# A change to a kernel

A Trainium2 kernel in raw Bass. Each change is traced through the code before it is run; then its result is given, and at the end why.

## The inputs

The reference program's inputs, by name, type and shape:

~~~text
x: float32 [8, 256, 256]
ctx_1024: float32 [8, 256, 256]
mask_BxS2_ff1: float32 [8, 256]
g_xattn: float32 [2]
g_ffn: float32 [2]
L0_ffn_Wg: float32 [256, 16]
L0_ffn_bg: float32 [16]
L0_ffn_W1: float32 [16, 256, 1024]
L0_ffn_b1: float32 [16, 1024]
L0_ffn_W2: float32 [16, 1024, 256]
L0_ffn_b2: float32 [16, 256]
L1_xattn_wq: float32 [256, 256]
L1_xattn_wk: float32 [256, 256]
L1_xattn_wv: float32 [256, 256]
L1_xattn_ln_gamma: float32 [256]
L1_xattn_ln_beta: float32 [256]
L1_xattn_dense_w: float32 [256, 256]
L1_xattn_dense_b: float32 [256]
L1_ffn_rn_g: float32 [256]
L1_ffn_rn_b: float32 [256]
L1_ffn_router_w: float32 [8, 256]
L1_ffn_router_b: float32 [8]
L1_ffn_ln_g: float32 [8, 256]
L1_ffn_ln_b: float32 [8, 256]
L1_ffn_w1: float32 [8, 256, 1024]
L1_ffn_b1: float32 [8, 1024]
L1_ffn_w2: float32 [8, 1024, 256]
L1_ffn_b2: float32 [8, 256]
~~~

## The kernel

This version passes the check below. Parts that the changes do not touch are left out, as marked.

~~~python
from contextlib import ExitStack
import numpy as np
import concourse.bass as bass
from concourse import mybir
F32, BF16, I32 = mybir.dt.float32, mybir.dt.bfloat16, mybir.dt.int32
ACT = mybir.ActivationFunctionType
ALU = mybir.AluOpType
AX = mybir.AxisListType
P = 128
B, S, D = 8, 256, 256
NT = B * S // P
H, DH = 16, 16
# ... lines 13 to 42 left out
def wait(e, sem, value):
    if not isinstance(value, int):
        e.wait_ge(sem, value)
        if e.engine in TICKS:
            e.sem_inc(TICKS[e.engine], 1)
    elif value > 0:
        e.wait_ge(sem, value)
# ... lines 50 to 62 left out
def attention(nc, top, a, K):
    x_sb, ctx_sb, gates, identf = K["x"], K["ctx"], K["gates"], K["identf"]
    next_dve, next_pool, _, _ = K["ln_b"]
    x, ctx_in, g_x, g_f = a["x"], a["ctx_1024"], a["g_xattn"], a["g_ffn"]
    with ExitStack() as ctx:
        sb = lambda n, s, d: ctx.enter_context(nc.sbuf_tensor("a_" + n, s, d))
        ps = lambda n, s, d: ctx.enter_context(nc.psum_tensor(n, s, d))
        sem = top
# ... lines 71 to 87 left out
        rz = sb("rz", [P, 2, 4], F32)
        on = sb("on", [P, 2, 4 * DH], F32)
# ... lines 90 to 98 left out
        s_cst, s_ones = sem("s_cst"), sem("s_ones")
# ... lines 100 to 165 left out
        def _(e):
# ... lines 167 to 205 left out
            def step(n):
# ... lines 207 to 238 left out
                if n.valid():
                    r = n.mod(4)
                    wait(e, s_pv, (n - 4).times(2, 3))
                    e.tensor_copy(v32[:, r, :, :, 0:DH],
                                  ctx_sb[:, bass.ds(n.tile(), 2), P * n.mod(2):P * n.mod(2) + P].rearrange(
# ... lines 244 to 257 left out
        def _(e):
            def normalise(n):
                wait(e, s_tt, (n - 2).times(1, 1))
                for c in range(2):
                    t = n.tile() + c
                    e.activation(qn[:, n.mod(2), c:c + 1, :], x_sb[:, bass.ds(t, 1), P * n.mod(2):P * n.mod(2) + P],
                                 ACT.Identity, bias=nmr[:, bass.ds(t, 1)], scale=rstd[:, bass.ds(t, 1)]).then_inc(s_qn, 1)
# ... lines 265 to 392 left out
        def _(e):
# ... lines 394 to 409 left out
            def pass1(n, h):
# ... lines 411 to 414 left out
                for c in range(2):
                    dst = S1[h % 2]
# ... lines 417 to 488 left out
    def __init__(self, e, sem, count=0):
        self.e, self.sem, self.count = e, sem, count
# ... lines 491 to 494 left out
FF = 1024
NJ = FF // P
E0, CAP = 16, P
E1 = 8
TOK = B * S
# ... lines 500 to 507 left out
GT = 4
def layer_norm_rows(sem, name, x_sb, tmp, twice=False, eps=1e-5, before=None):
# ... lines 510 to 512 left out
    order = [(g, 0) for g in range(groups)] if not twice else (
        [(0, 0)] + [v for g in range(1, groups) for v in ((g, 0), (g - 1, 1))] + [(groups - 1, 1)])
# ... lines 515 to 572 left out
    c(e.tensor_reduce(mx, lg, axis=AX.X, op=ALU.max))
# ... lines 574 to 577 left out
def keep_clock(e, bank, K, n):
    for _ in range(n):
        e.matmul(bank, K["onesb"][:], K["onesb"][:, 0:1].to_broadcast([P, bank.shape[1]]), start=True, stop=True)
# ... lines 581 to 588 left out
def expert_tiles(nc, sem, pre, K, tiles, rows_dram, y_dram, table, func, cols, load, load_small, side=None):
    w1, w2, s_w1, s_w2, ready = K["w1"], K["w2"], K["s_w1"], K["s_w2"], K["w_ready"]
    WR = len(s_w1)
    GR, YR = 8, 4
    AHEAD = GR - 2
    with ExitStack() as ctx:
        sb = lambda n, s, d: ctx.enter_context(nc.sbuf_tensor(pre + n, s, d))
        ps = lambda n, s, d: ctx.enter_context(nc.psum_tensor(pre + n, s, d))
        rows = sb("rows", [P, GR, D], F32)
# ... lines 598 to 604 left out
        T = [ps(f"T{i}", [P, 512], F32) for i in range(2)]
# ... lines 606 to 610 left out
        s_t, s_te, s_hp, s_h, s_d, s_y = (sem(pre + n) for n in ("t", "te", "hp", "h", "d", "y"))
# ... lines 612 to 746 left out
def top2_tiles(nc, sem, K, table, cols, load, load_small, out, s_gt):
    w1, w2, s_w1, s_w2, ready = K["w1"], K["w2"], K["s_w1"], K["s_w2"], K["w_ready"]
    WR, tiles = len(s_w1), SLOTS
    GR, YR = 8, 4
    AHEAD = GR - 2
    with ExitStack() as ctx:
        sb = lambda n, s: ctx.enter_context(nc.sbuf_tensor("e1_" + n, s, F32))
        ps = lambda n, s: ctx.enter_context(nc.psum_tensor("e1_" + n, s, F32))
        rows = sb("rows", [P, GR, D])
# ... lines 756 to 763 left out
        T = [ps(f"T{i}", [P, 512]) for i in range(2)]
# ... lines 765 to 769 left out
        s_t, s_te, s_hp, s_h, s_d, s_b, s_y, s_z = (sem("e1_" + n) for n in ("t", "te", "hp", "h", "d", "b", "y", "z"))
# ... lines 771 to 907 left out
    for dst, pattern, base, mul in ((place, [[1, P]], 0, 0), (part, [[0, NT]], 0, 1), (ttile, [[1, NT]], k * NT, 0)):
        e.iota(dst[:], pattern=pattern, base=base, channel_multiplier=mul, allow_small_or_imprecise_dtypes=True).then_inc(s, 1)
def store_rows(e, rows_dram, src, s_ln, s):
    for g in range(NT // GT):
        if s_ln is not None:
            e.wait_ge(s_ln, GT * g + GT)
        e.dma_start(rows_dram.rearrange("(t p) d -> p t d", p=P)[:, GT * g:GT * g + GT, :], src[:, GT * g:GT * g + GT, :]
                    ).then_inc(s, 16)
# ... lines 916 to 937 left out
def switch_layer(nc, sem, a, K):
    x_sb, gates = K["x"], K["gates"]
    with ExitStack() as ctx:
        sb = lambda n, s, d: ctx.enter_context(nc.sbuf_tensor("b_" + n, s, d))
# ... lines 942 to 944 left out
        s_par, s_b1, s_rt, s_sc, s_sd = (sem("b_" + n) for n in ("par", "b1", "rt", "sc", "scaled"))
        lin = K["lin"]
        lin.place(ctx, nc)
        with ExitStack() as c2:
            sb2 = lambda n, s, d: c2.enter_context(nc.sbuf_tensor("b_" + n, s, d))
            ps2 = lambda n, s, d: c2.enter_context(nc.psum_tensor("b_" + n, s, d))
# ... lines 951 to 953 left out
            xT = sb2("xT", [P, 4, 2, 2, P], F32)
            lg, w, iw, ex = (sb2(n, [P, NT, E0], F32) for n in ("lg", "w", "iw", "ex"))
# ... lines 956 to 963 left out
            TB = 2
            T = [ps2(f"T{i}", [P, 2, 2, P], F32) for i in range(TB)]
            turned = [ps2(f"CT{i}", [P, 512], F32)[:, 0:D] for i in range(2)]
            products = [ps2(f"KV{i}", [P, 512], F32)[:] for i in range(2)]
            L = ps2("L", [P, 512], F32)
            C = ps2("C", [P, 512], F32)
            Lv = L[:, 0:NT * E0].rearrange("p (t e) -> p t e", e=E0)
            Cv = C[:, 0:NT * E0].rearrange("p (t e) -> p t e", e=E0)
            ln_dve, _, ln_act, s_ln = K["ln_b"]
            xn = sb2("xn", [P, NT, D], F32)
            s_t, s_te, s_l, s_cn, s_ex, s_r2, s_io = (sem("b_" + n) for n in ("t", "te", "l", "cn", "ex", "r2", "io"))
            N_PAR, N_IO = 48, 4
            AT_OH, AT_EX = 6, 7
            with nc.Block() as block:
# ... lines 978 to 999 left out
                def _(e):
                    def logits(u):
                        e.wait_ge(s_te, u + 1)
                        for t in range(2):
                            for k in range(2):
                                i = e.matmul(Lv[:, 2 * u + t, :], xT[:, u % 4, t, k, :], wg[:, k, :], start=(k == 0), stop=(k == 1))
                        i.then_inc(s_l, 1)
                    lin.project(e, IN_FIRST, IN_ROUTING, turned, products)
                    e.wait_ge(s_par, 48)
                    for u in range(NT // 2):
# ... lines 1010 to 1014 left out
                        i.then_inc(s_t, 1)
# ... lines 1016 to 1020 left out
                    e.transpose(T[0][:, 0, 1, 0:ROWS], lin.crow[:], K["identf"][0:ROWS, 0:ROWS]).then_inc(s_b1, 1)
                    keep_clock(e, C[:], K, 12)
                    e.wait_ge(s_r2, AT_OH)
                    prefix_counts(e, Cv, oh, E0, K["tri"], K["onesb"]).then_inc(s_cn, 1)
                    lin.project(e, IN_ROUTING, IN_GAP, turned, products)
                    e.wait_ge(s_rt, 2)
                    e.wait_ge(s_sd, 2)
                    list_products(e, L[:, 256:256 + 3 * E0], ohp, rhs, True, True).then_inc(s_cn, 1)
                    keep_clock(e, C[:], K, 12)
                @block.scalar
                def _(e):
# ... lines 1032 to 1034 left out
                    e.activation(b1T[:], T[0][:, 0, 0, :], ACT.Copy).then_inc(s_b1, 1)
                    e.activation(lin.ccol[:], T[0][:, 0, 1, 0:ROWS], ACT.Copy).then_inc(s_b1, 1)
                    e.wait_ge(s_r2, AT_EX)
                    e.activation(ex[:], ex[:], ACT.Exp).then_inc(s_ex, 1)
                    copy = lambda o, i: e.activation(o, i, ACT.Copy)
                    lin.keep_turned(e, copy, IN_ROUTING, turned)
                    e.wait_ge(s_io, 4)
                    e.wait_ge(s_rt, 1)
# ... lines 1043 to 1045 left out
                def _(e):
                    ln_dve(e, 4)
                    lin.keep_vector(e, IN_FIRST, IN_ROUTING, turned, products, lin.value)
                    for u in range(NT // 2):
                        e.wait_ge(s_t, u + 1)
                        wait(e, s_l, u - 3)
                        e.tensor_copy(xT[:, u % 4], T[u % TB][:]).then_inc(s_te, 1)
                    e.wait_ge(s_l, NT // 2)
                    e.wait_ge(s_io, N_IO)
                    e.wait_ge(s_par, N_PAR)
# ... lines 1056 to 1062 left out
                    e.wait_ge(s_cn, 1)
# ... lines 1064 to 1069 left out
                    e.wait_ge(s_ex, 1)
# ... lines 1071 to 1073 left out
                    e.wait_ge(s_cn, 2)
# ... lines 1075 to 1078 left out
        def load_small(e, n, col, s_col, b2, s_b2):
            e.dma_start(col, b1T[:, bass.ds(n.times(NJ), NJ)]).then_inc(s_col, 16)
            e.dma_start(b2, a["L0_ffn_b2"][bass.ds(n.times(1), 1), :].to_broadcast([P, D])).then_inc(s_b2, 16)
        expert_tiles(nc, sem, "e0_", K, E0, K["rows"], K["y0"], table, ACT.Relu, NJ, load, load_small, side=lin)
def load_w0(e, a, n, second, dst, s):
# ... lines 1084 to 1087 left out
    e.dma_start(dst, src).then_inc(s, 16)
# ... lines 1089 to 1091 left out
class KeysValues:
    def __init__(self, a, sb, sem, K, rows):
        self.a, self.K, self.key = a, K, rows
# ... lines 1095 to 1122 left out
    def load_kv(self, e):
        half = lambda n: self.a["L1_xattn_" + n].rearrange("(k p) n -> p k n", p=P)
        e.dma_start(self.wkv[:, :, 0:D], half("wk")).then_inc(self.s_wkv, 16)
        e.dma_start(self.wkv[:, :, D:2 * D], half("wv")).then_inc(self.s_wkv, 16)
    def load(self, e):
        a, s = self.a, self.s_w
        half = lambda n: a["L1_xattn_" + n].rearrange("(k p) n -> p k n", p=P)
        row = lambda n: a["L1_xattn_" + n].rearrange("(o n) -> o n", o=1)
        e.dma_start(self.wq[:], half("wq")).then_inc(s, 16)
        e.dma_start(self.wd[:], half("dense_w")).then_inc(s, 16)
        e.dma_start(self.gam[:], row("ln_gamma").to_broadcast([P, D])).then_inc(s, 16)
        e.dma_start(self.bet[:], row("ln_beta").to_broadcast([P, D])).then_inc(s, 16)
# ... lines 1135 to 1139 left out
        sb = lambda n, s: ctx.enter_context(nc.sbuf_tensor("kv_" + n, s, F32))
# ... lines 1141 to 1144 left out
        self.mean, self.eps = sb("mean", [P, 6]), sb("eps", [P, 1])
    def unstage(self, e):
        e.memset(self.ones[:], 1.0 / D).then_inc(self.s_kg, 1)
        e.memset(self.eps[:], EPS_LN).then_inc(self.s_kg, 1)
# ... lines 1149 to 1205 left out
    def scalar(self, e, t):
        e.wait_ge(self.s_kb, 4 * t + 4)
        wait(e, self.s_kf, 5 * (t - 1))
        e.activation(self.rs[:, t % 2, :], self.mv[:, t % 2, :, 1], ACT.Sqrt, bias=self.eps[:]).then_inc(self.s_ks, 1)
# ... lines 1210 to 1223 left out
    def moments(self, e, t):
        r = t % 2
        e.wait_ge(self.s_kr, t + 1)
        for i, raw in enumerate((self.key[:, t, :], self.value(t))):
            e.bn_stats(self.st[:, r, i, :], raw).then_inc(self.s_kb, 1)
        e.wait_ge(self.s_kb, 4 * t + 2)
        for i in range(2):
            e.bn_aggr(self.mv[:, r, i, :], self.st[:, r, i, :]).then_inc(self.s_kb, 1)
    def complete(self, e, t):
        r = t % 2
        e.wait_ge(self.s_ks, t + 1)
        e.reciprocal(self.rs[:, r, :], self.rs[:, r, :]).then_inc(self.s_kf, 1)
        wait(e, self.s_kd, t - 1)
        for i, raw in enumerate((self.key[:, t, :], self.value(t))):
            e.scalar_tensor_tensor(self.tk[:, r, D * i:D * i + D], raw, self.mv[:, r, i, 0:1],
                                   self.gam[:], ALU.subtract, ALU.mult).then_inc(self.s_kf, 1)
        for i in range(2):
            e.wait_ge(self.s_kf, 5 * t + 2 + i)
            e.scalar_tensor_tensor(self.tk[:, r, D * i:D * i + D], self.tk[:, r, D * i:D * i + D], self.rs[:, r, i:i + 1],
                                   self.bet[:], ALU.mult, ALU.add).then_inc(self.s_kf, 1)
        e.wait_ge(self.s_kf, 5 * t + 4)
        e.tensor_scalar(self.key[:, t, :], self.tk[:, r, 0:D], 0.0, EPS_K, ALU.max, ALU.add).then_inc(self.s_kz, 1)
# ... lines 1246 to 1257 left out
    def pool(self, e, n):
# ... lines 1259 to 1262 left out
        if n < NT:
# ... lines 1264 to 1268 left out
            e.tensor_scalar(self.value(t), self.tk[:, t % 2, D:2 * D], em, None, ALU.mult).then_inc(self.s_kd, 1)
EPS_K, EPS_LN = 1e-6, 1e-6
HW = P + HU
ROWS = NT + 4
VW = D + 2
# ... lines 1274 to 1280 stand in the diff
        sb = lambda n, s, d=F32: ctx.enter_context(nc.sbuf_tensor("c_" + n, s, d))
        ps = lambda n: ctx.enter_context(nc.psum_tensor("c_" + n, [P, 512], F32))
        y0, s_y0 = lin.y0, lin.s_y0
# ... lines 1284 to 1286 left out
        xT = sb("xT", [P, 2, 2, P])
# ... lines 1288 to 1291 left out
        qT, qr = sb("qT", [P, 2, 2, P]), sb("qr", [P, 2, 2, P])
        zr = sb("zr", [P, 2, 2, HU])
        att, mixed = sb("att", [P, 4, D]), sb("mixed", [P, 4, D])
# ... lines 1295 to 1307 stand in the diff
        (s_cst, s_gb, s_db, s_kv, s_bd, s_ad, s_tx, s_xe, s_u, s_bn, s_rc, s_ap, s_qt, s_qe, s_rl, s_at, s_z, s_an, s_ot, s_oe,
         s_dd, s_d2, s_r2, s_dn, s_gm, s_x2) = (sem("c_" + n) for n in (
# ... lines 1310 to 1319 stand in the diff
                        e.dma_start(flat[b, :, P * (t % 2):P * (t % 2) + P, :].rearrange("h n d -> n h d"),
                                    att[:, t % 4, :].rearrange("p (h d) -> p h d", d=DH)).then_inc(s_fl[b % 2], 16)
                    e.wait_ge(s_fl[b % 2], 32 * (b // 2 + 1))
                    for t in (2 * b, 2 * b + 1):
                        wait(e, s_ot, t - 3)
# ... lines 1325 to 1330 stand in the diff
                c(e.memset(headm[:], 1.0))
                c(e.affine_select(out=headm[:], in_=headm[:], compare_op=ALU.is_ge, fill=0.0, base=0,
                                  pattern=[[-DH, HU]], channel_multiplier=1))
                c(e.affine_select(out=headm[:], in_=headm[:], compare_op=ALU.is_ge, fill=0.0, base=DH - 1,
                                  pattern=[[DH, HU]], channel_multiplier=-1))
                c(e.tensor_copy(mask[:, 0:P].rearrange("p (h d) -> p h d", d=DH),
                                headm[:].unsqueeze(2).to_broadcast([P, HU, DH])))
# ... lines 1338 to 1344 stand in the diff
                d(e.tensor_copy(dbt[:, 1, :], dbr[:]))
                d(e.tensor_tensor(dbt[:, 2, :], dbr[:], dbt[:, 1, :], ALU.subtract))
                assert d.count == 4
                e.wait_ge(s_gb, 2)
                def rectified(t):
# ... lines 1350 to 1352 left out
                    e.tensor_scalar(qr[:, r], qT[:, r], 0.0, EPS_K, ALU.max, ALU.add).then_inc(s_rl, 1)
                def scaled(t):
                    r = t % 2
                    e.wait_ge(s_dn, t + 1)
# ... lines 1357 to 1363 stand in the diff
                        scaled(i - LAG - 1)
            @block.tensor
            def _(e):
                def key_values(b):
                    wait(e, s_bd, 2 * (b - 1))
# ... lines 1369 to 1388 left out
                def turn_q(t):
                    e.wait_ge(s_ap, t + 1)
                    wait(e, s_qe, t)
                    for h in range(2):
                        i = e.transpose(QT[:, P * h:P * h + P], qh[:, t % 2, P * h:P * h + P], K["identf"][:])
                    i.then_inc(s_qt, 1)
# ... lines 1395 to 1400 stand in the diff
                    i.then_inc(s_at, 1)
                def turn_out(t):
                    e.wait_ge(s_mi[t % 4], 16 * (t // 4 + 1))
                    wait(e, s_oe, t)
                    for h in range(2):
                        i = e.transpose(OT[:, P * h:P * h + P], mixed[:, t % 4, P * h:P * h + P], K["identf"][:])
                    i.then_inc(s_ot, 1)
# ... lines 1408 to 1421 stand in the diff
                        attend(i - 4)
                    if 0 <= i - LAG < NT:
                        turn_out(i - LAG)
                    if 0 <= i - 3 < NT:
# ... lines 1426 to 1438 stand in the diff
                    e.activation(xT[:, t % 2].rearrange("p k t -> p (k t)"), TX[:, 0:D], ACT.Copy).then_inc(s_xe, 1)
                def apply(t):
                    e.wait_ge(s_rc, t + 1)
                    wait(e, s_qt, t - 1)
                    e.activation(qh[:, t % 2, :], U[t % 2], ACT.Copy, scale=rs[:, t % 2]).then_inc(s_ap, 1)
                def move_q(t):
                    e.wait_ge(s_qt, t + 1)
                    wait(e, s_rl, t - 1)
                    for h in range(2):
                        i = e.activation(qT[:, t % 2, h, :], QT[:, P * h:P * h + P], ACT.Identity,
                                         bias=lin.ccol[:, NT + 2 + h:NT + 3 + h], scale=lin.ccol[:, NT + h:NT + h + 1])
                    i.then_inc(s_qe, 1)
                def root(t):
                    e.wait_ge(s_vq, t + 1)
                    e.activation(rs[:, t % 2], rs[:, t % 2], ACT.Sqrt, bias=eps[:, 0:1]).then_inc(s_sq, 1)
                def root_out(t):
                    e.wait_ge(s_d2, 2 * t + 2)
                    e.activation(rs2[:, t % 2], mv2[:, t % 2, 1:2], ACT.Sqrt, bias=eps[:, 1:2]).then_inc(s_s2, 1)
                def move_out(t):
                    e.wait_ge(s_ot, t + 1)
                    wait(e, s_dd, t - 1)
                    e.activation(aT[:, t % 2].rearrange("p k t -> p (k t)"), OT[:, 0:D], ACT.Copy).then_inc(s_oe, 1)
                def apply_out(t):
# ... lines 1462 to 1467 stand in the diff
                    if 0 <= i - LAG - 1 < NT:
                        root_out(i - LAG - 1)
                    if 0 <= i - 2 < NT:
                        root(i - 2)
                    if 0 <= i - LAG < NT:
                        move_out(i - LAG)
                    if 0 <= i - 2 < NT:
                        apply(i - 2)
                    if 0 <= i - 3 < NT:
# ... lines 1477 to 1482 stand in the diff
                    e.wait_ge(s_kv, b + 1)
                    for h in range(2):
# ... lines 1485 to 1487 left out
                        e.tensor_scalar(bd[:, b, h, P:HW], mask[:, P:HW], z, None, ALU.mult).then_inc(s_bd, 1)
# ... lines 1489 to 1494 left out
                def measure_x(t):
                    e.wait_ge(s_ad, t + 1)
                    e.bn_stats(st[:, t % 4, 0, :], x_sb[:, t, :]).then_inc(s_bn, 1)
                def measure(t):
                    r = t % 2
                    e.wait_ge(s_u, t + 1)
                    e.bn_stats(st[:, t % 4, 1, :], U[r]).then_inc(s_bn, 1)
                    first = 4 * t + 1 + min(2, NT - t)
                    e.wait_ge(s_bn, first - 1)
                    e.bn_aggr(mvx[:, r, :], st[:, t % 4, 0, :]).then_inc(s_bn, 1)
                    e.wait_ge(s_bn, first)
                    e.bn_aggr(mvu[:, r, :], st[:, t % 4, 1, :]).then_inc(s_bn, 1)
                    e.wait_ge(s_bn, first + 2)
                    wait(e, s_ap, t - 1)
                    e.scalar_tensor_tensor(rs[:, r], mvx[:, r, 1:2], EPS_LN, mvu[:, r, 1:2], ALU.mult, ALU.add).then_inc(s_vq, 1)
                def inverse(t):
                    e.wait_ge(s_sq, t + 1)
                    e.reciprocal(rs[:, t % 2], rs[:, t % 2]).then_inc(s_rc, 1)
                def inverse_out(t):
                    e.wait_ge(s_s2, t + 1)
                    e.reciprocal(rs2[:, t % 2], rs2[:, t % 2]).then_inc(s_r2, 1)
                def divide(t):
# ... lines 1517 to 1520 left out
                    e.tensor_scalar(zr[:, r], AT[:, :, P:HW], EPS_K, None, ALU.add).then_inc(s_z, 1)
                    e.wait_ge(s_z, 2 * t + 1)
                    e.reciprocal(zr[:, r], zr[:, r]).then_inc(s_z, 1)
                    e.wait_ge(s_z, 2 * t + 2)
                    e.tensor_tensor(att[:, t % 4, :].rearrange("p (h g d) -> p h g d", h=2, d=DH),
                                    AT[:, :, 0:P].rearrange("p h (g d) -> p h g d", d=DH),
                                    zr[:, r].unsqueeze(3).to_broadcast([P, 2, HU, DH]), ALU.mult).then_inc(s_an, 1)
                def measure_out(t):
                    e.wait_ge(s_dd, t + 1)
                    e.bn_stats(st2[:, t % 2, :], DN[t % 2]).then_inc(s_d2, 1)
                    e.wait_ge(s_d2, 2 * t + 1)
                    e.bn_aggr(mv2[:, t % 2, :], st2[:, t % 2, :]).then_inc(s_d2, 1)
                def finish(t):
                    e.wait_ge(s_gm, 2 * t + 2)
# ... lines 1535 to 1544 stand in the diff
                        add_expert(i)
                    if i < NT:
                        measure_x(i)
                    if i < B:
# ... lines 1549 to 1551 left out
                    if 0 <= i - LAG - 1 < NT:
                        inverse_out(i - LAG - 1)
                    if 0 <= i - 4 < NT:
# ... lines 1555 to 1570 stand in the diff
            return e.value_load(etab[0:1, k, bass.ds(n.times(1), 1)], min_val=0, max_val=top)
        def load(e, n, second, dst, s, free):
            x, new = entry(e, n, 0, E1 - 1), entry(e, n, 1, 1)
# ... lines 1574 to 1578 left out
            e.dma_start(dst, src, **({} if n.reg is None and n.c < 2 else {"cond": new})).then_inc(s, 16)
        def load_small(e, n, col, s_col, b2, s_b2):
            x = entry(e, n, 0, E1 - 1)
            e.dma_start(col, par[:, bass.ds(x, 1), :]).then_inc(s_col, 16)
            e.dma_start(b2, a["L1_ffn_b2"][bass.ds(x, 1), :].to_broadcast([P, D])).then_inc(s_b2, 16)
# ... lines 1584 to 1594 stand in the diff
            asum = sb2("asum", [P, E1], BF16)
            t1 = sb2("t1", [P, 12, NT])
            gcat, gT = sb2("gcat", [P, 2, NT]), sb2("gT", [2 * NT, P])
            t8 = sb2("t8", [P, 6, E1])
            i8 = sb2("i8", [P, 2, E1], I32)
            HALF = (SLOTS + 1) // 2
            sf = sb2("sf", [P, 2 * HALF, E1])
            sg = sb2("sg", [P, SLOTS, E1])
            es = sb2("es", [P, 2, SLOTS])
            place = sb2("place", [P, P])
            part, ttile = sb2("part", [P, NT]), [sb2(f"ttile{i}", [P, NT]) for i in range(2)]
            si, sj = sb2("si", [P, 2, NT], I32), sb2("sj", [P, 2, NT], I32)
            s1, stl, spos = (sb2(n, [P, 2, NT]) for n in ("s1", "stl", "spos"))
            ohp = [sb2(f"ohp{i}", [P, NT, P], BF16) for i in range(2)]
# ... lines 1609 to 1642 stand in the diff
                           allow_small_or_imprecise_dtypes=True).then_inc(s_io, 1)
                    number_rows(e, place, part, ttile[0], 0, s_io)
                    e.iota(ttile[1][:], pattern=[[1, NT]], base=NT, channel_multiplier=0,
# ... lines 1646 to 1684 stand in the diff
                            e.wait_ge(s_sd[q], k + 1)
                        i = list_products(e, L[:, 256:256 + 3 * SLOTS], ohp[k], rhs[k], k == 0, k == 1)
# ... lines 1687 to 1700 stand in the diff
                    for k in range(2):
                        e.wait_ge(s_rt, k + 1)
                        list_scaled(e, rhs[k], part, None, s_sd[0])
                    e.wait_ge(s_gc, 1)
# ... lines 1705 to 1729 stand in the diff
                    c(e.tensor_tensor(both[:], oh[0], oh[1], ALU.add))
                    c(e.memset(one8, 1.0))
                    with nc.allow_low_precision("counts of at most 16"):
                        c(e.tensor_reduce(asum[:], both[:].rearrange("p t e -> p e t"), axis=AX.X, op=ALU.add))
                    assert c.count == AT_BOTH
                    c(e.tensor_tensor(dif, m2, m1, ALU.subtract))
# ... lines 1736 to 1741 stand in the diff
                    c(e.tensor_tensor_scan(endt, one8, tf, 0.0, ALU.mult, ALU.add))
                    c(e.tensor_tensor(base, endt, tf, ALU.subtract))
                    c(e.tensor_scalar(base, base, float(P), None, ALU.mult))
# ... lines 1745 to 1750 left out
                    e.tensor_copy(etab[:], es[:]).then_inc(s_et, 1)
# ... lines 1752 to 1766 left out
                    e.wait_ge(s_ex, 1)
# ... lines 1768 to 1772 left out
                    e.wait_ge(s_cn, 2)
# ... lines 1774 to 1776 left out
        top2_tiles(nc, sem, K, table, N_COL, load, load_small, out, s_gt)
# ... lines 1778 to 1797 left out
def program(nc, a, out):
    with ExitStack() as ctx:
        sb = lambda n, s, d: ctx.enter_context(nc.sbuf_tensor(n, s, d))
        sem = lambda n: ctx.enter_context(nc.semaphore(n))
        K = {"x": sb("x_sb", [P, NT + 2, D], F32), "ctx": sb("ctx_sb", [P, NT + 2, D], F32),
             "gates": sb("gates", [P, 8], F32)}
        for q in (mybir.EngineType.Pool, mybir.EngineType.SP):
            TICKS[q] = ctx.enter_context(nc.semaphore(f"tick_{len(TICKS)}"))
        K["identf"] = sb("identf", [P, P], F32)
# ... lines 1807 to 1813 left out
        K["rows"] = nc.dram_tensor("rows", [TOK, D], F32, kind="Internal").ap()
# ... lines 1815 to 1819 left out
        tmp = (sb("stats2", [P, NT, 6], F32), sb("mv2", [P, NT, 2], F32), sb("vare2", [P, NT], F32), K["ln"][3],
               sb("rstd2", [P, NT], F32), sb("nmr2", [P, NT], F32))
# ... lines 1822 to 1828 stand in the diff
            with Phase(nc) as phase:
                attention(nc, phase, a, K)
# ... lines 1831 to 1837 stand in the diff
         "L0_ffn_W2", "L0_ffn_b2", "L1_xattn_wq", "L1_xattn_wk", "L1_xattn_wv", "L1_xattn_ln_gamma",
         "L1_xattn_ln_beta", "L1_xattn_dense_w", "L1_xattn_dense_b", "L1_ffn_rn_g", "L1_ffn_rn_b",
         "L1_ffn_router_w", "L1_ffn_router_b", "L1_ffn_ln_g", "L1_ffn_ln_b", "L1_ffn_w1", "L1_ffn_b1",
# ... lines 1841 to 1851 left out
~~~

## The check

Each version is built for the chip and then run in the instruction-level simulator with its race detector on. The run must end, and the outputs must be finite and agree with the reference within bounds. A version can fail by a data race, a semaphore race, a deadlock, NaN or inf, wrong values, a read of memory that it has not written, or a refusal by the build. The simulator fills memory that was never written with NaN and refuses most reads of bytes that still belong to an earlier tile.

## Change 1, to the kernel above

~~~diff
--- before.py
+++ after.py
@@ -1274,7 +1274,10 @@
 LEAD = 2
 Y0_GROUPS = ((0, 2), (2, 6), (6, NT))
 VSLOTS = 17
-def linear_attention(nc, sem, a, K):
+N_COL = NJ + 4
+R_B1, R_G, R_B, R_W, R_RG, R_RB, R_END = 0, 64, 80, 96, 112, 114, 116
+EPS_Z = 1e-5
+def linear_attention(nc, sem, a, K, out):
     x_sb, gates, lin = K["x"], K["gates"], K["lin"]
     wq, wd, db, gam, bet = lin.wq, lin.wd, lin.db, lin.gam, lin.bet
     with ExitStack() as ctx:
@@ -1295,13 +1298,24 @@
         aT = sb("aT", [P, 2, 2, P])
         dn = sb("dn", [P, 2, D])
         st2, mv2, rs2 = sb("st2", [P, 2, 6]), sb("mv2", [P, 2, 2]), sb("rs2", [P, 2, 1])
-        eps = sb("eps", [P, 2])
+        eps = sb("eps", [P, 3])
+        top = K["top"]
+        raw, colT, rb = sb("raw", [R_END, P]), sb("colT", [P, R_END]), sb("rb", [P, E1])
+        onesq, wr, wb = sb("onesq", [P, P]), sb("wr", [P, 2, E1]), sb("wb", [P, 2, E1])
+        rbw = sb("rbw", [P, E1])
+        std, mvd, rd = sb("std", [P, NT, 6]), sb("mvd", [P, NT, 2]), sb("rd", [P, NT, 1])
+        z, zT = K["z"], sb("zT", [P, 4, 2, P])
         flat = nc.dram_tensor("c_flat", [B, H, S, DH], F32, kind="Internal").ap()
         TX, QT, OT, AT = (ps(n) for n in ("TX", "QT", "OT", "AT"))
+        params = AT[:, 0:R_END]
         AT = AT[:, 0:2 * HW].rearrange("p (h w) -> p h w", h=2)
         UB, DNB = ([ps(f"{n}{i}") for i in range(2)] for n in ("U", "DN"))
         U, DN = ([v[:, 0:D] for v in ring] for ring in (UB, DNB))
         banks = DNB
+        ZT, LG = [TX[:, 0:D], UB[1][:, 0:D]], UB[0][:, 0:NT * E1].rearrange("p (t e) -> p t e", e=E1)
+        s_raw, s_cl, s_wr, s_rbm, s_rb = (sem("c_" + n) for n in ("raw", "cl", "wr", "rbm", "rbw"))
+        s_ds, s_rz, s_zi, s_zz, s_zt, s_ze, s_lg, s_lge = (
+            sem("c_" + n) for n in ("ds", "rz", "zi", "zz", "zt", "ze", "lg", "lge"))
         s_fl = [sem(f"c_fl{i}") for i in range(2)]
         s_mi = [sem(f"c_mi{i}") for i in range(4)]
         s_vq, s_sq, s_s2 = sem("c_vq"), sem("c_sq"), sem("c_s2")
@@ -1310,10 +1324,21 @@
              "cst", "gb", "dbt", "kv", "bd", "ad", "tx", "xe", "u", "bn", "rc", "ap", "qt", "qe", "rl", "at", "z", "an", "ot", "oe",
              "dd", "d2", "r2", "dn", "gm", "x2"))
         LAG = 8
-        END = NT + LAG + 3
+        END = NT + LAG + 5
+        def tiles_at(i):
+            return [t for t in range(NT) if max(t + LAG + 3, NT + 1 + t // 2) == i]
         with nc.Block() as block:
             @block.sync
             def _(e):
+                half = lambda n: a["L1_ffn_" + n].rearrange("e (k i) -> (e k) i", i=P)
+                line = lambda n: a["L1_ffn_" + n].rearrange("(k i) -> k i", i=P)
+                e.dma_start(raw[R_B1:R_G, :], a["L1_ffn_b1"].rearrange("e (j i) -> (e j) i", i=P)).then_inc(s_raw, 16)
+                e.dma_start(raw[R_G:R_B, :], half("ln_g")).then_inc(s_raw, 16)
+                e.dma_start(raw[R_B:R_W, :], half("ln_b")).then_inc(s_raw, 16)
+                e.dma_start(raw[R_W:R_RG, :], half("router_w")).then_inc(s_raw, 16)
+                e.dma_start(raw[R_RG:R_RB, :], line("rn_g")).then_inc(s_raw, 16)
+                e.dma_start(raw[R_RB:R_END, :], line("rn_b")).then_inc(s_raw, 16)
+                e.dma_start(rb[:], a["L1_ffn_router_b"].rearrange("(o n) -> o n", o=1).to_broadcast([P, E1])).then_inc(s_raw, 16)
                 for b in range(B):
                     for t in (2 * b, 2 * b + 1):
                         e.wait_ge(s_an, t + 1)
@@ -1325,6 +1350,8 @@
                         e.dma_start(mixed[:, t % 4, :],
                                     flat[b].rearrange("h (r i) d -> (h r) (i d)", i=DH)[P * (t % 2):P * (t % 2) + P, :]
                                     ).then_inc(s_mi[t % 4], 16)
+                store_rows(e, out.rearrange("b s d -> (b s) d"), x_sb, s_x2, K["s_kept"])
+                store_rows(e, K["rows"], z, s_zz, K["s_kept"])
             @block.gpsimd
             def _(e):
                 c = Chain(e, s_cst)
@@ -1338,7 +1365,9 @@
                 c(e.tensor_copy(mask[:, P:HW], headm[:]))
                 c(e.memset(eps[:, 0:1], EPS_LN * 1e-5))
                 c(e.memset(eps[:, 1:2], EPS_LN))
-                assert c.count == 7
+                c(e.memset(eps[:, 2:3], EPS_Z * EPS_Z))
+                c(e.memset(onesq[:], 1.0))
+                assert c.count == 9
                 d = Chain(e, s_db)
                 d(e.tensor_copy(dbt[:, 0, :], db[:]))
                 d(e.tensor_tensor(dbr[:], db[:], dbt[:, 0, :], ALU.subtract))
@@ -1357,7 +1386,17 @@
                     e.tensor_tensor(dn[:, r], dn[:, r], gam[:], ALU.mult).then_inc(s_gm, 1)
                     e.wait_ge(s_gm, 2 * t + 1)
                     e.tensor_tensor(dn[:, r], dn[:, r], bet[:], ALU.add).then_inc(s_gm, 1)
+                def columns():
+                    e.wait_ge(s_cl, 2)
+                    for dst, r0, n in ((0, R_B1, NJ), (NJ, R_G, 2), (NJ + 2, R_B, 2)):
+                        e.tensor_copy(top["par"][:, :, dst:dst + n], colT[:, r0:r0 + n * E1].rearrange("p (e n) -> p e n", n=n))
+                    for k in range(2):
+                        for dst, r0 in ((wr, R_RG), (wb, R_RB)):
+                            i = e.tensor_scalar(dst[:, k, :], colT[:, R_W + k:R_RG:2], colT[:, r0 + k:r0 + k + 1], None, ALU.mult)
+                    i.then_inc(s_wr, 1)
                 for i in range(END):
+                    if i == 4:
+                        columns()
                     if 0 <= i - 3 < NT:
                         rectified(i - 3)
                     if 0 <= i - LAG - 1 < NT:
@@ -1395,6 +1434,7 @@
                 def attend(t):
                     e.wait_ge(s_rl, t + 1)
                     e.wait_ge(s_bd, 2 * (t // 2 + 1))
+                    e.wait_ge(s_cl, 2)
                     wait(e, s_an, t)
                     for h in range(2):
                         i = e.matmul(AT[:, h, :], qr[:, t % 2, h, :], bd[:, t // 2, h, :], start=True, stop=True)
@@ -1408,14 +1448,40 @@
                 def dense(t):
                     e.wait_ge(s_oe, t + 1)
                     wait(e, s_dn, t - 1)
+                    e.wait_ge(s_rb, 1)
                     e.wait_ge(s_bd, 2 * B)
                     for k in range(2):
                         e.matmul(DN[t % 2], aT[:, t % 2, k, :], wd[:, k, :], start=(k == 0), stop=False)
                     for j in range(3):
                         i = e.matmul(DN[t % 2], K["onesb"][0:1, :], dbt[0:1, j, :], start=False, stop=(j == 2))
                     i.then_inc(s_dd, 1)
+                def turn_params():
+                    e.wait_ge(s_raw, 16 * 7)
+                    e.transpose(params, raw[:], K["identf"][0:R_END, 0:R_END]).then_inc(s_cl, 1)
+                def router_bias():
+                    e.wait_ge(s_wr, 1)
+                    e.wait_ge(s_cst, 9)
+                    e.wait_ge(s_bd, 2 * (B - 1))
+                    for k in range(2):
+                        i = e.matmul(DNB[0][:, 0:E1], onesq[:], wb[:, k, :], start=(k == 0), stop=(k == 1))
+                    i.then_inc(s_rbm, 1)
+                def turn_z(t):
+                    e.wait_ge(s_zz, t + 1)
+                    wait(e, s_ze, t - 1)
+                    for k in range(2):
+                        i = e.transpose(ZT[t % 2][:, P * k:P * k + P], z[:, t, P * k:P * k + P], K["identf"][:])
+                    i.then_inc(s_zt, 1)
+                def logits(t):
+                    e.wait_ge(s_ze, t + 1)
+                    for k in range(2):
+                        i = e.matmul(LG[:, t, :], zT[:, t % 4, k, :], wr[:, k, :], start=(k == 0), stop=(k == 1))
+                    i.then_inc(s_lg, 1)
                 key_values(0)
                 for i in range(END):
+                    if i >= NT + LAG:
+                        keep_clock(e, QT[:], K, 2)
+                    if 0 <= i - LAG - 1 < NT:
+                        dense(i - LAG - 1)
                     if 0 <= i - 1 < NT:
                         turn_x(i - 1)
                     if 0 <= i - 4 < NT:
@@ -1426,13 +1492,19 @@
                         turn_q(i - 3)
                     if 0 <= i - 1 < NT:
                         queries(i - 1)
-                    if 0 <= i - LAG < NT:
-                        dense(i - LAG)
+                    if i == 2:
+                        turn_params()
+                    if i == 8:
+                        router_bias()
                     if i + 1 < B:
                         key_values(i + 1)
+                    for t in tiles_at(i - 2):
+                        logits(t)
+                    for t in tiles_at(i - 1):
+                        turn_z(t)
             @block.scalar
             def _(e):
-                e.wait_ge(s_cst, 7)
+                e.wait_ge(s_cst, 9)
                 def move_x(t):
                     e.wait_ge(s_tx, t + 1)
                     wait(e, s_u, t - 1)
@@ -1462,6 +1534,13 @@
                     e.wait_ge(s_r2, t + 1)
                     wait(e, s_x2, t - 1)
                     e.activation(dn[:, t % 2, :], DN[t % 2], ACT.Copy, scale=rs2[:, t % 2]).then_inc(s_dn, 1)
+                def root_z(t):
+                    e.wait_ge(s_ds, 2 * t + 2)
+                    e.activation(rd[:, t], mvd[:, t, 1:2], ACT.Sqrt, bias=eps[:, 2:3], scale=1.0 + EPS_Z).then_inc(s_rz, 1)
+                def move_z(t):
+                    e.wait_ge(s_zt, t + 1)
+                    wait(e, s_lg, t - 3)
+                    e.activation(zT[:, t % 4].rearrange("p k t -> p (k t)"), ZT[t % 2], ACT.Copy).then_inc(s_ze, 1)
                 for i in range(END):
                     if 0 <= i - 1 < NT:
                         move_x(i - 1)
@@ -1477,6 +1556,13 @@
                         move_q(i - 3)
                     if 0 <= i - LAG - 1 < NT:
                         apply_out(i - LAG - 1)
+                    if i == 2:
+                        e.wait_ge(s_cl, 1)
+                        e.activation(colT[:], params, ACT.Copy).then_inc(s_cl, 1)
+                    for t in tiles_at(i - 1):
+                        move_z(t)
+                    for t in tiles_at(i):
+                        root_z(t)
             @block.vector
             def _(e):
                 def block_diagonal(b):
@@ -1535,10 +1621,22 @@
                     e.tensor_tensor(x_sb[:, t, :], x_sb[:, t, :], dn[:, t % 2, :], ALU.add).then_inc(s_x2, 1)
                 for w in (gam, bet):
                     e.tensor_scalar(w[:], w[:], gates[:, 3:4], None, ALU.mult).then_inc(s_gb, 1)
+                def measure_z(t):
+                    e.wait_ge(s_x2, t + 1)
+                    e.bn_stats(std[:, t, :], x_sb[:, t, :]).then_inc(s_ds, 1)
+                    e.wait_ge(s_ds, 2 * t + 1)
+                    e.bn_aggr(mvd[:, t, :], std[:, t, :]).then_inc(s_ds, 1)
+                def normalise(t):
+                    e.wait_ge(s_rz, t + 1)
+                    e.reciprocal(rd[:, t], rd[:, t]).then_inc(s_zi, 1)
+                    e.wait_ge(s_zi, t + 1)
+                    e.tensor_scalar(z[:, t, :], x_sb[:, t, :], mvd[:, t, 0:1], rd[:, t], ALU.subtract, ALU.mult).then_inc(s_zz, 1)
                 e.wait_ge(s_cst, 5)
                 for i in range(END):
                     if 0 <= i - LAG - 1 < NT:
                         measure_out(i - LAG - 1)
+                    for t in tiles_at(i - 1):
+                        normalise(t)
                     if 0 <= i - 2 < NT:
                         measure(i - 2)
                     if i < NT:
@@ -1555,16 +1653,24 @@
                         divide(i - 4)
                     if 0 <= i - LAG - 2 < NT:
                         finish(i - LAG - 2)
+                    if i == 8:
+                        e.wait_ge(s_raw, 16 * 7)
+                        e.wait_ge(s_rbm, 1)
+                        e.tensor_tensor(rbw[:], DNB[0][:, 0:E1], rb[:], ALU.add).then_inc(s_rb, 1)
+                    for t in tiles_at(i):
+                        measure_z(t)
+                e.wait_ge(s_lg, NT)
+                e.wait_ge(s_rb, 1)
+                e.tensor_tensor(top["lg"][:], LG, rbw[:].unsqueeze(1).to_broadcast([P, NT, E1]), ALU.add).then_inc(s_lge, 1)
+                e.wait_ge(s_lge, 1)
 def top2_layer(nc, sem, a, K, out):
     x_sb, gates = K["x"], K["gates"]
-    N_COL = NJ + 4
-    R_B1, R_G, R_B, R_W, R_RG, R_RB, R_END = 0, 64, 80, 96, 112, 114, 116
+    par, lg = K["top"]["par"], K["top"]["lg"]
     with ExitStack() as ctx:
         sb = lambda n, s, d=F32: ctx.enter_context(nc.sbuf_tensor("d_" + n, s, d))
         table = sb("table", [P, SLOTS, 3], I32)
-        par = sb("par", [P, E1, N_COL])
         etab = sb("etab", [P, 2, SLOTS], I32)
-        s_par, s_rt, s_sc, s_et = sem("d_par"), sem("d_rt"), sem("d_sc"), sem("d_et")
+        s_rt, s_et = sem("d_rt"), sem("d_et")
         s_od, s_gc, s_gt = sem("d_od"), sem("d_gc"), sem("d_gt")
         s_sd = [sem("d_scaled_act"), sem("d_scaled_pool")]
         def entry(e, n, k, top):
@@ -1584,11 +1690,7 @@
         with ExitStack() as c2:
             sb2 = lambda n, s, d=F32: c2.enter_context(nc.sbuf_tensor("d_" + n, s, d))
             ps2 = lambda n, s, d=F32: c2.enter_context(nc.psum_tensor("d_" + n, s, d))
-            raw = sb2("raw", [R_END, P])
-            colT = sb2("colT", [P, R_END])
-            rb = sb2("rb", [P, E1])
-            xT = sb2("xT", [P, 4, 2, 2, P])
-            lg, w, iw, cb = (sb2(n, [P, NT, E1]) for n in ("lg", "w", "iw", "cb"))
+            w, iw, cb = (sb2(n, [P, NT, E1]) for n in ("w", "iw", "cb"))
             ohs, w2 = sb2("ohs", [P, 2, NT, E1]), sb2("w2", [P, 2, NT, E1])
             oh = [ohs[:, i] for i in range(2)]
             both = sb2("both", [P, NT, E1], BF16)
@@ -1609,34 +1711,21 @@
             rhs = [sb2(f"rhs{i}", [P, NT, 3, SLOTS], BF16) for i in range(2)]
             lf = sb2("lf", [P, 2, SLOTS])
             li = sb2("li", [P, SLOTS], I32)
-            T = [ps2(f"T{i}", [P, 2, 2, P]) for i in range(4)]
-            L, C, G = ps2("L", [P, 512]), ps2("C", [P, 512]), ps2("G", [P, 512])
-            Lv = L[:, 0:NT * E1].rearrange("p (t e) -> p t e", e=E1)
+            F, L, C, G = (ps2(n, [P, 512]) for n in ("F", "L", "C", "G"))
             Cv = C[:, 0:NT * E1].rearrange("p (t e) -> p t e", e=E1)
-            (ln_dve, ln_pool, ln_act, s_ln), z = K["ln_d"]
-            s_t, s_te, s_l, s_cn, s_ex, s_r2, s_io, s_cl = (sem("d_" + n) for n in ("t", "te", "l", "cn", "ex", "r2", "io", "cl"))
-            N_PAR, N_IO = 16 * 7, 6
-            AT_BOTH, AT_DIFF, AT_GATES = 15, 16, 2
+            s_cn, s_ex, s_r2, s_io = (sem("d_" + n) for n in ("cn", "ex", "r2", "io"))
+            N_IO = 6
+            AT_BOTH, AT_DIFF, AT_GATES = 14, 15, 2
             with nc.Block() as block:
                 @block.sync
                 def _(e):
-                    half = lambda n: a["L1_ffn_" + n].rearrange("e (k i) -> (e k) i", i=P)
-                    e.dma_start(raw[R_B1:R_G, :], a["L1_ffn_b1"].rearrange("e (j i) -> (e j) i", i=P)).then_inc(s_par, 16)
-                    e.dma_start(raw[R_G:R_B, :], half("ln_g")).then_inc(s_par, 16)
-                    e.dma_start(raw[R_B:R_W, :], half("ln_b")).then_inc(s_par, 16)
-                    e.dma_start(raw[R_W:R_RG, :], half("router_w")).then_inc(s_par, 16)
-                    e.dma_start(raw[R_RG:R_RB, :], a["L1_ffn_rn_g"].rearrange("(k i) -> k i", i=P)).then_inc(s_par, 16)
-                    e.dma_start(raw[R_RB:R_END, :], a["L1_ffn_rn_b"].rearrange("(k i) -> k i", i=P)).then_inc(s_par, 16)
-                    e.dma_start(rb[:], a["L1_ffn_router_b"].rearrange("(o n) -> o n", o=1).to_broadcast([P, E1])).then_inc(s_par, 16)
-                    store_rows(e, out.rearrange("b s d -> (b s) d"), x_sb, None, s_sc)
-                    store_rows(e, K["rows"], z, s_ln, s_sc)
                     e.wait_ge(s_et, 1)
                     for n in range(2):
                         load(e, Unit(n), 0, K["w1"][:, n], K["s_w1"][n], lambda: None)
                         load(e, Unit(n), 1, K["w2"][:, n], K["s_w2"][n], lambda: None)
                     e.wait_ge(s_gc, 2)
                     e.dma_start(K["gate2"].rearrange("(o p) d -> o (p d)", p=P), gT[:]).then_inc(s_gt, 16)
-                    e.wait_ge(s_sc, 32 * (NT // GT))
+                    e.wait_ge(K["s_kept"], 32 * (NT // GT))
                 @block.gpsimd
                 def _(e):
                     e.iota(iw[:], pattern=[[0, NT], [-1, E1]], base=E1, channel_multiplier=0,
@@ -1646,39 +1735,16 @@
                            allow_small_or_imprecise_dtypes=True).then_inc(s_io, 1)
                     e.iota(sf[:], pattern=[[1, HALF], [HALF, 2], [0, E1]], base=0, channel_multiplier=0,
                            allow_small_or_imprecise_dtypes=True).then_inc(s_io, 1)
-                    ln_pool(e)
                     for k in range(2):
                         e.wait_ge(s_rt, k + 1)
                         list_scaled(e, rhs[k], None, ttile[k][:], s_sd[1])
                 @block.tensor
                 def _(e):
-                    def logits(u):
-                        e.wait_ge(s_te, u + 1)
-                        for t in range(2):
-                            for k in range(2):
-                                i = e.matmul(Lv[:, 2 * u + t, :], xT[:, u % 4, t, k, :], colT[:, R_W + k:R_RG:2], start=(k == 0), stop=(k == 1))
-                        i.then_inc(s_l, 1)
-                    e.wait_ge(s_par, 16 * 7)
-                    e.transpose(G[:, 0:R_END], raw[:], K["identf"][0:R_END, 0:R_END]).then_inc(s_cl, 1)
-                    e.wait_ge(s_cl, 2)
-                    keep_clock(e, C[:], K, 16)
-                    for u in range(NT // 2):
-                        e.wait_ge(s_ln, 2 * u + 2)
-                        wait(e, s_te, u - 3)
-                        keep_clock(e, C[:], K, 1)
-                        for t in range(2):
-                            for k in range(2):
-                                i = e.transpose(T[u % 4][:, t, k, :], z[:, 2 * u + t, P * k:P * k + P], K["identf"][:])
-                        i.then_inc(s_t, 1)
-                        if u >= 2:
-                            logits(u - 2)
-                    logits(NT // 2 - 2)
-                    logits(NT // 2 - 1)
                     keep_clock(e, C[:], K, 20)
                     e.wait_ge(s_r2, AT_BOTH)
                     prefix_counts(e, Cv, both, E1, K["tri"], K["onesb"])
                     e.matmul(G[:, 256:256 + E1], K["onesb"][:], asum[:], start=True, stop=True).then_inc(s_cn, 1)
-                    keep_clock(e, T[0][:].rearrange("p a b t -> p (a b t)"), K, 20)
+                    keep_clock(e, F[:], K, 20)
                     for k in range(2):
                         e.wait_ge(s_rt, k + 3)
                         for q in range(2):
@@ -1687,14 +1753,9 @@
                     i.then_inc(s_cn, 1)
                     e.wait_ge(s_od, AT_GATES)
                     e.transpose(G[0:2 * NT, 0:P], gcat[:].rearrange("p o t -> p (o t)"), K["identf"][:]).then_inc(s_gc, 1)
-                    keep_clock(e, T[0][:].rearrange("p a b t -> p (a b t)"), K, 12)
+                    keep_clock(e, F[:], K, 12)
                 @block.scalar
                 def _(e):
-                    e.wait_ge(s_cl, 1)
-                    e.activation(colT[:], G[:, 0:R_END], ACT.Copy).then_inc(s_cl, 1)
-                    e.wait_ge(s_cl, 2)
-                    for t in range(NT):
-                        ln_act(e, t, z)
                     e.wait_ge(s_r2, AT_DIFF)
                     e.activation(t1[:, 4, :], t1[:, 3, :], ACT.Exp).then_inc(s_ex, 1)
                     e.wait_ge(s_io, N_IO)
@@ -1705,25 +1766,11 @@
                     e.activation(gT[:], G[0:2 * NT, 0:P], ACT.Copy).then_inc(s_gc, 1)
                 @block.vector
                 def _(e):
-                    ln_dve(e)
-                    e.wait_ge(s_cl, 2)
-                    for dst, r0, n in ((0, R_B1, NJ), (NJ, R_G, 2), (NJ + 2, R_B, 2)):
-                        e.tensor_copy(par[:, :, dst:dst + n], colT[:, r0:r0 + n * E1].rearrange("p (e n) -> p e n", n=n)).then_inc(s_cl, 1)
-                    for u in range(NT // 2):
-                        e.wait_ge(s_t, u + 1)
-                        wait(e, s_l, u - 3)
-                        for k in range(2):
-                            i = e.tensor_scalar(xT[:, u % 4, :, k, :], T[u % 4][:, :, k, :], colT[:, R_RG + k:R_RG + k + 1],
-                                                colT[:, R_RB + k:R_RB + k + 1], ALU.mult, ALU.add)
-                        i.then_inc(s_te, 1)
-                    e.wait_ge(s_l, NT // 2)
-                    e.wait_ge(s_io, N_IO)
-                    e.wait_ge(s_par, N_PAR)
+                    e.wait_ge(s_io, 1)
                     c = Chain(e, s_r2)
                     m1, m2, wm, dif, ed, pp = (t1[:, i, :] for i in range(6))
                     tf, endt, base, one8 = (t8[:, i, :] for i in range(4))
                     sh = [P, NT, E1]
-                    c(e.tensor_tensor(lg[:], Lv, rb[:].unsqueeze(1).to_broadcast([P, NT, E1]), ALU.add))
                     first_max(c, e, lg[:], E1, m1, w[:], wm, oh[0], iw[:])
                     c(e.scalar_tensor_tensor(lg[:], oh[0], -3.0e38, lg[:], ALU.mult, ALU.add))
                     first_max(c, e, lg[:], E1, m2, w[:], wm, oh[1], iw[:])
@@ -1736,6 +1783,7 @@
                     assert c.count == AT_DIFF
                     o = Chain(e, s_od)
                     e.wait_ge(s_cn, 1)
+                    e.wait_ge(s_io, N_IO)
                     c(e.tensor_scalar(i8[:, 0, :], G[:, 256:256 + E1], float(P - 1), None, ALU.add))
                     c(e.tensor_scalar(i8[:, 1, :], i8[:, 0, :], 7, None, ALU.logical_shift_right))
                     c(e.tensor_copy(tf, i8[:, 1, :]))
@@ -1822,7 +1870,9 @@
         rows = sb("rows_sb", [P, NT, D], F32)
         K["lin"] = KeysValues(a, sb, sem, K, rows)
         K["ln_b"] = layer_norm_rows(sem, "b_ln", K["x"], tmp)
-        K["ln_d"] = layer_norm_rows(sem, "d_ln", K["x"], tmp, twice=True), rows
+        K["z"] = rows
+        K["top"] = {"par": sb("top_par", [P, E1, N_COL], F32), "lg": sb("top_lg", [P, NT, E1], F32)}
+        K["s_kept"] = sem("s_kept")
         with expert_weights(nc, sem, "w0_", K, 4):
             K["w_ready"] = 4
             K["lin"].stage()
@@ -1831,7 +1881,7 @@
             with Phase(nc) as phase:
                 switch_layer(nc, phase, a, K)
             with Phase(nc) as phase:
-                linear_attention(nc, phase, a, K)
+                linear_attention(nc, phase, a, K, out)
         with Phase(nc) as sem, expert_weights(nc, sem, "w1_", K, 2):
             top2_layer(nc, sem, a, K, out)
 NAMES = ["x", "ctx_1024", "mask_BxS2_ff1", "g_xattn", "g_ffn", "L0_ffn_Wg", "L0_ffn_bg", "L0_ffn_W1", "L0_ffn_b1",
~~~

### Trace

1. Hunks in order.
 - Globals N_COL and R_* are hoisted and EPS_Z is added.
 - `linear_attention` gains `out`. New SBUF: raw, colT, rb, onesq, wr, wb, rbw, std, mvd, rd, zT; `eps` grows to 3 columns.
 - `params` is a view of the AT bank, `ZT` of TX and UB[1], `LG` of UB[0]. There are 13 new semaphores, and END = 16+8+5 = 29.
 - Sync: seven parameter loads on s_raw, and two `store_rows` on K["s_kept"].
 - Pool: the s_cst chain goes from 7 to 9, plus `columns()` at i == 4.
 - PE: `attend` waits s_cl, `dense` waits s_rb and moves to the top of i = t+9; turn_params, router_bias, turn_z, logits and keep_clock on QT are added.
 - ACT: the colT copy, root_z and move_z. DVE: measure_z, normalise, the rbw add and the final lg add.
 - `top2_layer`: the norm, transposes and logits leave; PSUM becomes F, L, C, G; AT_BOTH is 14 and AT_DIFF 15.
 - `program`: K["z"], K["top"], K["s_kept"].

2. Schedule. `max(t + LAG + 3, NT + 1 + t // 2)` gives t=0,1 → 17; 2,3 → 18; 4,5 → 19; 6,7 → 20; 8,9 → 21; 10,11 → 22; 12 → 23; 13 → 24; 14 → 25; 15 → 26. Every tile appears once, in ascending order. logits(15) falls at i = 28, the last trip of range(29). All counters reach 16.

3. Parameters. `e.wait_ge(s_raw, 16 * 7)` takes the full 112 of seven DMAs, so no partial count is trusted. Rows 0:64, 64:80, 80:96, 96:112, 112:114 and 114:116 fill raw with no unwritten row. The transpose of [116,128] gives [128,116] in `params`. ACT waits s_cl 1 and copies to colT (s_cl 2). AT is next written by attend(0) at i = 4, behind `e.wait_ge(s_cl, 2)`. No overlap on that bank.

4. `columns()`. Pool waits s_cl 2 and touches SBUF only. Only the last of seven instructions increments s_wr. Could an earlier wb[:,0] write be outstanding? The Trainium skill's GPSIMD page says each Q7 core finishes its share of N before N+1, and completion needs all eight cores, so the last completion covers the earlier ones. The page's stale-read warning concerns partitions written by another core; here each core reads its own partitions of colT, written by ACT. Row R_W + 2e + k is picked by `colT[:, R_W + k:R_RG:2]`, [P,8]. Values are right.

5. Router bias in DNB[0]. At i = 8 PE waits s_wr 1, s_cst 9 (onesq is the ninth Pool op: 4 + 1 + 4) and s_bd 14. The last key_values call is key_values(7) at i = 6. Its wait `2 * (b - 1)` implies a ring of two by b, so bank 0's last user is b = 6, whose reader is finished at s_bd 14. The matmul lines themselves are left out. DVE reads DNB[0] after s_rbm 1 and increments s_rb; dense(0) at i = 9 waits s_rb 1 before rewriting the bank.

6. Does the moved `dense` cycle? dense(t) at PE i = t+9 needs s_oe t+1 (ACT move_out at t+8) and s_dn t-1 (apply_out(t-2) at t+7). DVE measure_out(t), ACT root_out(t) and apply_out(t) all sit in i = t+9 and need s_dd t+1, now issued at the top of that trip. move_out(t) needs s_dd t-1, from dense(t-2) at t+7. For t=0: dense at 9, s_rb from DVE's trip 8. For t=15: dense at 24, finish at 25, measure_z at 26. No backward edge.

7. Reused banks at the tail. turn_z(0) writes TX at i = 18; queries(15) at i = 16 followed the copy out of TX. turn_z(1) writes UB[1] at i = 18, after turn_q(15) in the same trip waited s_ap 16. apply(15) reads U[1] and waited s_rc 16, which follows measure(15)'s read. logits(0) writes UB[0] at i = 19, covered too by s_ap 16. keep_clock on QT starts at i = 24; attend(15) at i = 19 waited s_rl 16, which follows move_q(15). Closed.

8. ZT and zT rings. turn_z(t) waits s_ze t-1, so move_z(t-2) has emptied that bank. For t=3 at i = 19 it needs move_z(1), ACT trip 18. move_z(t) waits s_lg t-3: t=5 at ACT 20 needs logits(1), PE 19. move_z(15) at 27 needs logits(11), PE 24. zT slot t%4 is free each time.

9. `has_written` in LG. Each tile's `start` clears bits over the whole bank, but its two matmuls are adjacent, so no other group is open. Clearing leaves data intact, as the skill's PSUM page states. The final read waits s_lg 16 and has one PSUM operand beside SBUF rbw.

10. DVE/ACT chain for z. DVE measure_z(0) at 17: s_x2 1 came at 10; s_ds 1, then 2. ACT root_z(0) at the end of 17; DVE normalise(0) at 18; PE turn_z(0) at the end of 18; ACT move_z(0) at 18. Could ACT's late wait block DVE's trip 18? DVE waits there on earlier ACT trips only. For t=15: 26, 27, 27, 27, logits 28. Acyclic.

11. Arithmetic. Normalising twice gives (x-m)/sqrt(v + e(v+e)) = (x-m)/sqrt(v(1+e) + e²). The code has `scale=1.0 + EPS_Z` and bias e² = 1e-10, written as the eighth Pool op; ACT waits s_cst 9. The logits z·(g·w) + Σ b·w + rb equal the former form.

12. z is the key buffer of `KeysValues(a, sb, sem, K, rows)`. normalise(0) at DVE 18 overwrites key tile 0; key reads ended with key_values(7), and DVE itself waited s_kv in block_diagonal(7). Closed by `e.wait_ge(s_kv, b + 1)`.

13. Stores. Each group waits 4g+4 on s_x2 or s_zz. Eight DMAs give 128 on s_kept; top2 waits 32*4 = 128 before its gathers. They may cross the phase end, but x_sb, z and s_kept belong to `program`, and no printed top2 line writes x_sb or z. DRAM rows was last gathered in the switch layer, whose tiles consumed it.

14. `top2_layer`. Removing one chained op makes 14 and 15. `e.wait_ge(s_io, 1)` covers iw, the first Pool iota in an in-order queue; the six increments are 1+3+1+1, and N_IO is awaited before sf is used. Removed waits: s_cl, s_par, s_te, s_l. Their products par and lg now come from the previous block; par's Pool writes precede s_wr, lg is followed by s_lge 1. PSUM is four banks here and eight in the linear phase.

15. Space and names. The added c_ bytes per partition are about 6.4 KiB, plus 896 for top_par and top_lg; the total cannot be formed. A tensor and a semaphore both called c_wr resembles the existing pair c_dn. `z` in block_diagonal sits inside that function, so the closure in normalise keeps K["z"].

16. Weighing. No fault was found. The riskiest new access is router_bias writing DNB[0] between key_values and dense, closed by `e.wait_ge(s_bd, 2 * (B - 1))` on one side and `e.wait_ge(s_rb, 1)` on the other. Remaining doubt lies in the unseen bank choice of key_values and in SBUF space. The forecast is a pass.

Verdict before the run: it passes the check (chance of passing: 84 in 100).

### Result

The version failed with a data race.

~~~text
RaceCondition: Single-core race (core 0)
WRITE(e1_rows) without proper synchronization with prior op READ(d_gT) that updates d_gt to 16, but this WRITE only waited on d_gt >= 0 since its last clear or decrement (34 increments before that are not counted). Both are SDMA packets (numbered per (queue, engine) ring, over the whole run, in the order their producers registered them): prior is packets on HWDGE queue of SP (qSPDynamicHW) engines 0,1,2,3,4,5,6,7,8,9,10,11,12,13,14,15 (#318 on engine 0); current is packets on SWDGE queue 0 (qPoolDynamic) engines 0,1,2,3,4,5,6,7,8,9,10,11,12,13,14,15 (#36 on engine 0): different DMA queues, and [cut]
Prior Instruction I-6903 :  SP DMACopy wait:S[d_gc]>=2 out=[dt.float32@gate2_set:[[128, 32], [1, 128]]] in=[dt.float32@d_gT_set:[[128, 32], [1, 128]]] queue=qSPDynamicHW mode=Copy oob_is_err=True cce_op=AluOpType.bypass single_packet=False ant_dge_precooked=True  update:S[d_gt]+=16
Current Instruction I-12814 :  PL DMACopy out=[dt.float32@e1_rows_set+1024:[[2048, 128], [1, 256]]] in=[dt.float32@rows_set:[[256, 2048], [1, 256]], dt.int32@d_table_set+12:[[117, 128], [1, 1]], R[Pool_val_2047_12812]] queue=qPoolDynamic mode=Copy oob_is_err=False cce_op=AluOpType.bypass single_packet=False ant_dge_precooked=False  update:S[e1_rw4]+=16
~~~

## Trying a fix

The message names a Pool gather writing `e1_rows` at +1024 and an earlier SP DMA still reading `d_gT`, the store into `gate2` that adds 16 to d_gt. `gT` is an `sb2` tensor, freed with `c2`, so `top2_tiles` may place `rows` on its bytes. SP's last wait covers only `s_kept`, not this store. Change 1 removed `raw`, `colT`, `rb`, `xT` and `lg`, about 9.6 KiB per partition allocated ahead of `gT`; likely that moved `gT` down under slot 1 of `rows`. A repair must have the store's full 16 on `s_gt` before the block ends. One wait in SP's program does it for every later tensor; enlarging the layout again would only hide the overlap. The message is cut after "different DMA queues, and". Other printed DMAs of phase-local tensors are waited for.

~~~diff
--- before.py
+++ after.py
@@ -1727,4 +1727,5 @@
                     e.dma_start(K["gate2"].rearrange("(o p) d -> o (p d)", p=P), gT[:]).then_inc(s_gt, 16)
                     e.wait_ge(K["s_kept"], 32 * (NT // GT))
+                    e.wait_ge(s_gt, 16)
                 @block.gpsimd
                 def _(e):
~~~

The store is the only printed producer on `s_gt`, so 16 is its full completion and the wait ends. SP then reaches the end of the block only after `gT` has been read, and the gathers come from a later block. SP's wait depends on `s_gc` 2 alone, which PE and ACT supply without SP, so no cycle arises. Space is unchanged. The remaining risk is another reuse of freed bytes, hidden until now, in the left-out lines of `top2_tiles`. Chance of passing: 87 in 100.

The patched version passed the check.

The run confirms that the added `s_gt` wait lets the version pass; the patched version was not run on a chip. It cures the fault and keeps the change. It gives up the overlap of the `gate2` store with the end of the block; a wait before the first gather in `top2_tiles`, left out here, might keep more. "slot 1" is false: element offset 1024 over 256 per slot is slot 4. "about 9.6 KiB" is 9712 bytes, 9.5 KiB. "A repair must have the store's full 16 on `s_gt` before the block ends" is too strict: the wait need only come before the first write to the bytes of `gT`. "SP's wait depends on `s_gc` 2 alone" is false too: in SP's program it also stands behind the waits on `s_et` and `s_kept`, and `s_gc` itself needs `s_od` from DVE. The patch adds no wait ahead of these, and the run ended.

## Why change 1 failed

The deciding rule is in the Trainium skill's DMA page: between DMAs on different queues, as here, issue order gives nothing, and a wait on the first one's full completion count gives an order. Before the change, layout alone kept this pair apart. With stacked addresses and no padding, `gT` now spans bytes 4752 to 5264 of `c2`, and slot 4 of `rows` spans 4096 to 5120. A chip can be harmed, since late reads would send gathered rows to `gate2` as gates; how often was not measured.

The trace in hindsight. Step 13 went wrong by omission: it checked the DMAs that outlive a block only for `s_kept` ("x_sb, z and s_kept belong to `program`"). The SP DMA of the next block that reads `gT` was never visited.

That DMA also stands in the kernel before the change. There 9712 more bytes stood in front, so `gT` began at 14464, past the 8192 bytes of `rows`; whatever lay over `gT` then is in lines left out. Step 14 listed removed waits but not this address shift, and its list also omits `s_t`, `s_ln` and `s_sc`.

Step 15's "about 6.4 KiB" is 6356 bytes, 6.2 KiB. It weighed space as a total only. Step 16's "No fault was found" is false.

Step 10's "DVE waits there on earlier ACT trips only" is false as well: in trip 18 `inverse_out(9)` waits for `root_out(9)`, which ACT runs in its own trip 18. No cycle follows, since ACT issues `root_out(9)` before `move_z(0)`, and DVE issues `normalise(0)` before `inverse_out(9)`.

To carry over. When a change adds, removes or resizes tensors on a scoped SBUF stack, recompute the offsets of those that move, and for each DMA that reads or writes a tensor of the scope, find the wait on its completion semaphore before the scope closes or before the next tensor on those bytes is written.
